# A change to a kernel

A Trainium2 kernel in raw Bass. Each change is traced through the code before it is run; then its result is given, and at the end why.

## The inputs

From the reference program:

~~~python
kernel_name = 'mk_adj_preln_d4_adj_r2_a3d23a'
~~~

The reference program's inputs, by name, type and shape:

~~~text
x: float32 [1354, 256]
adj: float32 [1354, 1354]
L0_gnn_W_sa: float32 [256, 256]
L0_gnn_a_sa: float32 [1, 512]
L0_gnn_W_gcnb: float32 [256, 256]
L0_gnn_b_gcnb: float32 [256]
L0_gnn_Wa: float32 [1, 512]
L0_gnn_ba: float32 [1]
L0_gnn_Wb: float32 [1, 512]
L0_gnn_bb: float32 [1]
L1_gnn_W: float32 [4, 64, 64]
L1_gnn_V: float32 [4, 2, 64, 1]
L1_gnn_enc_bn_gamma: float32 [256]
L1_gnn_enc_bn_beta: float32 [256]
L1_gnn_enc_mlp_W: float32 [256, 256]
L1_gnn_enc_mlp_b: float32 [256]
L1_gnn_enc_mlp_bn_gamma: float32 [256]
L1_gnn_enc_mlp_bn_beta: float32 [256]
L1_gnn_dec_mlp_W: float32 [256, 256]
L1_gnn_dec_mlp_b: float32 [256]
L1_gnn_dec_mlp_bn_gamma: float32 [256]
L1_gnn_dec_mlp_bn_beta: float32 [256]
L2_gnn_W: float32 [256, 256]
L2_gnn_b: float32 [256]
L3_gnn_weight: float32 [256, 256]
L3_gnn_bias: float32 [256]
~~~

## The kernel

This version passes the check below. Parts that the changes do not touch are left out, as marked.

~~~python
from contextlib import ExitStack
import concourse.bass as bass
from concourse import mybir
F32 = mybir.dt.float32
F16 = mybir.dt.float16
ALU = mybir.AluOpType
ACT = mybir.ActivationFunctionType
AX_X = mybir.AxisListType.X
ds = bass.ds
P = 128
LN_EPS = 1e-5
BN_EPS = 1e-6
# ... lines 13 to 15 left out
def gnn_stack(nc, x_in, adj_t, weights, blocks, cols, rows, out):
    N = out.shape[0]
    D = out.shape[1]
    T = -(-N // P)
    NP = T * P
    W = adj_t.shape[1]
    NC = 3
    C = W // NC
    LAST = N - (T - 1) * P
    F = D // P
    H = 4
# ... lines 27 to 29 left out
    (W_SA, W_SA_T, MLP_E, MLP_D, W_L2, W_L3) = range(6)
    (W_BD, W_BD_T) = range(2)
    (E_G, E_B, EM_B, EM_G, EM_BB, DM_B, DM_G, DM_BB) = range(8)
    R_GCNB, R_L2B, R_L3B, R_BA = 0, D, 2 * D, 3 * D
    NR = 3 * D + 2
    with ExitStack() as ctx:
        def sb(name, width, dt=F32):
            return ctx.enter_context(nc.sbuf_tensor("sb_" + name, [P, width], dt))
        def sem(name):
            return ctx.enter_context(nc.semaphore(name))
        at = sb("adj_t", T * W, F16)
# ... lines 41 to 45 left out
        s_acc = shared[:, T * D:T * D + NP]
        d_acc = shared[:, T * D + NP:T * D + NP + NP // 2].bitcast(F16)
        back = shared[:, 0:RING * W]
        ht = sb("ht", F * NP)
        ga = sb("ga", F * NP)
        gb = sb("gb", F * NP)
        rinv = sb("rinv", F * NP)
        frow = sb("frow", H * W)
# ... lines 54 to 61 left out
        rowv = sb("rowv", NR)
# ... lines 63 to 67 left out
        c1 = sb("c1", F * 8)
        f2 = sb("f2", H * T)
        ident = sb("ident", P)
        ones = sb("ones", P)
        ones16 = sb("ones16", 2, F16)
# ... lines 73 to 82 left out
        nodev = sb("nodev", 16 * T)
        bnst = sb("bnst", F * NC * 6)
        bnag = sb("bnag", F * 2)
        bnv = sb("bnv", F * 4)
# ... lines 87 to 97 stand in the diff
        spill = nc.dram_tensor("spill", [2 * T * P, W], F32, kind="Internal").ap()
        def fm(a, width=NP):
            return a[:, :].rearrange("p (f n) -> p f n", f=F)
        def chunks(a, f=0, width=NP):
            return a[:, f * width:f * width + W].rearrange("p (c n) -> p c n", c=NC)
        adj_ld = [sem(f"adj_loaded{j}") for j in range(T)]
# ... lines 104 to 109 stand in the diff
        consts = sem("consts_ready")
        stats_done = sem("stats_done")
        x_done = sem("x_done")
        lnvar = sem("ln_var")
        lnpow = sem("ln_pow")
        h_done = sem("h_done")
        h16_hi = sem("h_high_part")
        h16_done = sem("h16_done")
        tr_done = sem("transposed")
        tr_copied = sem("transposes_copied")
        dve_own = sem("dve_own")
        act_own = sem("act_own")
        pool_own = sem("pool_own")
        c0_mm, c0_copied, r3_mm, r3_copied, srow_mm, srow_copied = (
            sem("c0_mm"), sem("c0_copied"), sem("r3_mm"), sem("r3_copied"), sem("srow_mm"), sem("srow_copied"))
        cb_ready = sem("cb_ready")
        agg_done, agg_copied = sem("aggregated"), sem("aggregate_copied")
        tile_arg, tile_tanh, tile_exp, tile_masked, tile_used, tile_summed = (
            sem("tile_arg"), sem("tile_tanh"), sem("tile_exp"), sem("tile_masked"), sem("tile_used"), sem("tile_summed"))
# ... lines 129 to 136 stand in the diff
            sem("normalised"), sem("proj_mm"), sem("bn_var"), sem("bn_pow"), sem("bn_cols"), sem("affine_done"),
            sem("mlp_mm"), sem("mlp_min"), sem("mlp_act"), sem("mlp_sum"))
        sim_mm, sim_exp, nrm_done, nrm_pow, hn_done, hn_copied = (
            sem("sim_mm"), sem("sim_exp"), sem("norm_done"), sem("norm_pow"), sem("hn_done"), sem("hn_copied"))
        out_stored = sem("out_stored")
        f2_mm, f2_copied, c1_mm, dec_ready, hn_mm, hi_done, sq_done, bias_done, s3_mm = (
            sem("f2_mm"), sem("f2_copied"), sem("c1_mm"), sem("dec_ready"), sem("hn_mm"), sem("hi_done"),
            sem("sq_done"), sem("bias_done"), sem("s3_mm"))
# ... lines 145 to 147 left out
        landing = ([ring[:, k * W:(k + 1) * W] for k in range(RING)] + [tt[:, k * W:(k + 1) * W] for k in range(3)]
                   + [a[:, f * NP:f * NP + W] for a in (rinv, gb, ga) for f in range(F)])[:T]
        xb = shared[:, 0:T * D]
        PL = [(t, min(t + 6, T)) for t in range(0, T, 6)]
        saved, ring_saved, loaded = [sem("saved0"), sem("saved1")], sem("ring_saved"), [sem("loaded0"), sem("loaded1")]
        misc_mm, misc_read, frow_ready, rbc_ready, norm_dec = (
# ... lines 154 to 160 stand in the diff
        N0, NE, ND, N3 = T, H * T, 2 * T, T
        B0, BE, BD, B3 = 0, N0, N0 + NE, N0 + NE + ND
        block = ctx.enter_context(nc.Block())
        @block.sync
        def _(sp):
            for k in range(3):
                a, b = X_CUTS[k], X_CUTS[k + 1]
                sp.dma_start(x[:, a * D:b * D].rearrange("p (t d) -> p t d", d=D),
                             x_in[a * P:b * P, :].rearrange("(t p) d -> p t d", p=P)).then_inc(x_ld[k], 16)
            def load_w(dst, src, s):
                sp.dma_start(dst.rearrange("p (f n) -> p f n", f=F),
                             src.rearrange("(f p) n -> p f n", p=P)).then_inc(s, 16)
# ... lines 173 to 176 left out
            for j in range(T):
                sp.dma_start(landing[j], adj_t[j * P:(j + 1) * P, :]).then_inc(adj_ld[j], 16)
                if j == 1:
                    sp.dma_start(rowv[:, :], rows.partition_broadcast(P)).then_inc(w0_loaded, 16)
# ... lines 181 to 188 left out
            sp.sem_inc(ring_saved, BE)
            k = 0
            for hd in range(H):
                if hd % 2:
                    with sp.Fori(0, T) as j:
                        sp.wait_ge(tile_masked, BE + hd * T + j + 1)
                        sp.sem_inc(ring_saved, 1)
                    continue
                for j in range(T):
                    slot = (BE + hd * T + j) % RING
                    sp.wait_ge(tile_masked, BE + hd * T + j + 1)
                    sp.dma_start(spill[k * P:(k + 1) * P, :], ring[:, slot * W:(slot + 1) * W])\
                      .then_inc(saved[k % 2], 16)
                    if j:
                        sp.wait_ge(saved[(k - 1) % 2], 16 * ((k - 1) // 2 + 1))
                        sp.sem_inc(ring_saved, 1)
                    k += 1
                sp.wait_ge(saved[(k - 1) % 2], 16 * ((k - 1) // 2 + 1))
                sp.sem_inc(ring_saved, 1)
            for k in range(2 * T):
                if k >= 2:
                    sp.wait_ge(loaded[k % 2], 16 * (k // 2))
                if k >= RING:
                    sp.wait_ge(tile_used, BD + k - RING + 1)
# ... lines 213 to 219 stand in the diff
            sp.wait_ge(out_stored, 32)
        @block.gpsimd
        def _(pool):
            own = [0]
            def link(ins):
                own[0] += 1
                ins.then_inc(pool_own, 1)
                pool.wait_ge(pool_own, own[0])
# ... lines 228 to 232 left out
            pool.affine_select(out=epsv[:, T - 1:T], in_=epsv[:, T - 1:T], compare_op=ALU.is_ge, fill=0.0,
                               base=LAST - 1, pattern=[[0, 1]], channel_multiplier=-1).then_inc(consts, 1)
            pool.memset(ones[:, :], 1.0).then_inc(consts, 1)
            pool.memset(ones16[:, :], 1.0).then_inc(consts, 1)
            pool.memset(mhalf[:, :], -0.5).then_inc(consts, 1)
            for a, v in ((ga, 0.0), (gb, 0.0), (rinv, 1.0)):
                pool.memset(fm(a)[:, :, W:NP], v).then_inc(consts, 1)
# ... lines 240 to 242 left out
            def norm_power(layer):
                pool.wait_ge(lnvar, layer + 1)
                link(pool.tensor_tensor(rstd[:, :], lnt[:, 4 * T:5 * T], mhalf[:, :], ALU.pow))
                pool.tensor_tensor(nmr[:, :], lnt[:, 5 * T:6 * T], rstd[:, :], ALU.mult).then_inc(lnpow, 1)
# ... lines 247 to 310 left out
        def _(act):
            act.preload_act_table(ACT.Exp)
            act.wait_ge(consts, NCONST)
            def norm_apply(layer):
                act.wait_ge(lnpow, layer + 1)
                for t in range(T):
                    act.activation(h[:, t * D:(t + 1) * D], x[:, t * D:(t + 1) * D], ACT.Relu, bias=nmr[:, t:t + 1],
                                   scale=rstd[:, t:t + 1]).then_inc(h_done, 1)
            def copy_aggregate(done, count, dst):
                act.wait_ge(done, count)
                act.activation(chunks(dst), ps[:, 0:NC, 0:C], ACT.Copy).then_inc(agg_copied, 1)
            norm_apply(0)
            for k, (a, b) in enumerate(PL):
                act.wait_ge(h_done, b)
                act.activation(h_hi[:, a * D:b * D], h[:, a * D:b * D], ACT.Copy).then_inc(h16_hi, 1)
            for j in range(CD, T):
                if j == CD + 3:
                    act.wait_ge(srow_mm, 1)
                    act.activation(chunks(frow, 0, W), ps[:, 2:2 + NC, 0:C], ACT.Copy).then_inc(srow_copied, 1)
                act.wait_ge(adj_ld[j], 16)
                act.activation(at[:, j * W:(j + 1) * W], landing[j], ACT.Copy).then_inc(cast_act, 1)
            act.wait_ge(r3_copied, 4)
            def score_exp(j):
                act.wait_ge(tile_arg, j + 1)
                act.wait_ge(r3_copied, 4)
                act.activation(ring[:, ds((j % RING) * W, W)], tt[:, ds((j % 2) * W, W)], ACT.Exp,
                               bias=srt[:, ds(j, 1)], scale=-1.0).then_inc(tile_exp, 1)
# ... lines 338 to 341 left out
            act.wait_ge(xb_added, 2 * T)
            act.activation(gates, gates, ACT.Tanh, scale=0.5).then_inc(gate_tanh, 1)
            with act.Fori(0, T) as t:
                act.wait_ge(gate_attn, 1)
                act.activation(xb[:, ds(t * D, D)], xb[:, ds(t * D, D)], ACT.Copy,
                               scale=attn[:, ds(t + T, 1)]).then_inc(xb_scaled, 1)
            with act.Fori(RING, T) as j:
                act.wait_ge(tile_used, j - RING + 1)
# ... lines 350 to 360 stand in the diff
                               bias=f2[:, ds(head_of(m) * T + node_of(m), 1)], scale=0.5).then_inc(tile_tanh, 1)
            def exp(base, m):
                act.wait_ge(tile_tanh, base - BE + m + 1)
                act.wait_ge(tile_used, base + m - RING + 1)
                act.wait_ge(ring_saved, BE + NE if base == BD else base + m - RING + 1)
# ... lines 366 to 377 stand in the diff
                act.wait_ge(bn_cols, F * k + 1)
                act.activation(chunks(dst), src, ACT.Identity, bias=bnv[:, 2 * F:2 * F + 1],
                               scale=bnv[:, F:F + 1]).then_inc(aff_act, 1)
            def elu_exp_part(n, f, nbias, ready, count):
                e = frow[:, 2 * f * W:(2 * f + 1) * W]
                act.wait_ge(ready, count)
                act.activation(e.rearrange("p (c n) -> p c n", c=NC), ps[:, f * NC:(f + 1) * NC, 0:C], ACT.Relu,
                               bias=nbias, scale=-1.0).then_inc(elu_relu, 1)
                act.wait_ge(elu_relu, n + 1)
                act.activation(e, e, ACT.Exp, scale=-1.0).then_inc(elu_exp, 1)
            by_head = (lambda m: m // T, lambda m: m % T)
# ... lines 389 to 395 stand in the diff
            batch_affine(0, gb, ps[:, 0:NC, 0:C])
            act.wait_ge(ncol_ready, 1)
            for f in range(F):
                elu_exp_part(f, f, ncol[:, f:f + 1], mlp_mm, f + 1)
            batch_affine(1, ht, chunks(ga))
            for r in range(TR):
                act.wait_ge(tr_done, 2 * TR + r + 1)
                k = min(2, T - 2 * r) * D
                act.activation(h[:, 2 * r * D:2 * r * D + k], ps[:, 6 + r % 2, 0:k], ACT.Copy).then_inc(tr_copied, 1)
# ... lines 405 to 413 stand in the diff
                elu_exp_part(2 * F + f, f, ncol[:, 2 * F + f:2 * F + f + 1], mlp_mm, F + f + 1)
            batch_affine(2, ht, chunks(ga))
            norm_apply(2)
            for k, (a, b) in enumerate(PL):
# ... lines 418 to 436 stand in the diff
                               ACT.Copy).then_inc(hi_done, 1)
            with act.Fori(0, T) as j:
                act.wait_ge(tile_used, B3 + j - RING + 1)
                act.wait_ge(tile_summed, 2 * T + 1 + j - RING + 1)
                for c in range(NC):
                    act.wait_ge(sim_mm, NC * j + c + 1)
                    act.wait_ge(hi_done, TR)
                    act.activation(ring[:, ds(((B3 + j) % RING) * W + c * C, C)],
                                   psf[:, ds((6 + (j + c) % 2) * 512, C)], ACT.Exp).then_inc(sim_exp, 1)
            copy_aggregate(tile_used, B3 + T, ga)
        @block.vector
        def _(dve):
            own = [0]
            def link(ins):
                own[0] += 1
                ins.then_inc(dve_own, 1)
                dve.wait_ge(dve_own, own[0])
            def note(ins):
                own[0] += 1
                ins.then_inc(dve_own, 1)
            def row_stats(t):
                dve.bn_stats(stats[:, ds(t * 6, 6)], x[:, ds(t * D, D)]).then_inc(stats_done, 1)
            def norm_stats(layer):
                dve.wait_ge(stats_done, T * (layer + 1))
                s = stats[:, :].rearrange("p (t k) -> p k t", k=6)
                total, diff, m2, d2, var, nmean = (lnt[:, k * T:(k + 1) * T] for k in range(6))
                note(dve.tensor_tensor(total, s[:, 1], s[:, 4], ALU.add))
                note(dve.tensor_tensor(diff, s[:, 1], s[:, 4], ALU.subtract))
                link(dve.tensor_tensor(m2, s[:, 2], s[:, 5], ALU.add))
                note(dve.tensor_tensor(d2, diff, diff, ALU.mult))
                note(dve.tensor_scalar(nmean, total, -0.5, None, ALU.mult))
                link(dve.tensor_scalar(m2, m2, 1.0 / D, LN_EPS, ALU.mult, ALU.add))
                dve.scalar_tensor_tensor(var, d2, 0.25, m2, ALU.mult, ALU.add).then_inc(lnvar, 1)
            def copy_transposes(batch, dst):
                for r in range(TR):
                    dve.wait_ge(tr_done, batch * TR + r + 1)
                    k = min(2, T - 2 * r) * P
                    dve.tensor_copy(fm(dst)[:, :, 2 * r * P:2 * r * P + k],
                                    ps[:, 6 + r % 2, 0:F * 2 * P].rearrange("p (f n) -> p f n", f=F)[:, :, 0:k])\
                       .then_inc(tr_copied, 1)
# ... lines 477 to 482 stand in the diff
                    row_stats(t)
            norm_stats(0)
            def cast(j):
                dve.wait_ge(adj_ld[j], 16)
                dve.tensor_copy(at[:, j * W:(j + 1) * W], landing[j]).then_inc(cast_dve, 1)
# ... lines 488 to 521 left out
            def score_arg(j):
                dve.scalar_tensor_tensor(tt[:, ds((j % 2) * W, W)], frow[:, 0:W], sr99[:, ds(j, 1)],
                                         frow[:, W:2 * W], ALU.add, ALU.max).then_inc(tile_arg, 1)
            def mask(n, j):
                dve.wait_ge(tile_exp, n + 1)
                w = ring[:, ds((n % RING) * W, W)]
                dve.tensor_tensor(w, w, at[:, ds(j * W, W)], ALU.mult).then_inc(tile_masked, 1)
# ... lines 529 to 534 left out
            for t in range(T):
                dve.wait_ge(xb_mm, t + 1)
                dve.tensor_tensor(xb[:, t * D:(t + 1) * D], ps[:, 6 + t % 2, 0:D], rowv[:, R_GCNB:R_GCNB + D],
                                  ALU.add).then_inc(xb_added, 1)
                dve.tensor_tensor(gates.rearrange("p (k t) -> p t k", k=2)[:, t], ps[:, 6 + t % 2, D:DG],
                                  gab.rearrange("p (k t) -> p t k", k=2)[:, t], ALU.add).then_inc(xb_added, 1)
            dve.wait_ge(gate_tanh, 1)
            dve.tensor_scalar(attn, gates, 0.5, 0.5, ALU.mult, ALU.add).then_inc(gate_attn, 1)
# ... lines 543 to 546 left out
            link(dve.tensor_scalar(x[:, :], x[:, :], 0.5, None, ALU.add))
            copy_aggregate(tile_used, B0 + T, gb)
            dve.wait_ge(sums_mm, 1)
            link(dve.tensor_scalar(rs, ps[:, 6, 2 * T:3 * T], L0_EPS, None, ALU.add))
# ... lines 551 to 581 stand in the diff
            for hd in range(H):
                dve.tensor_scalar(cb[:, hd * P:(hd + 1) * P], ones[:, :],
                                  c1[:, (hd // 2) * 8 + 2 * hd:(hd // 2) * 8 + 2 * hd + 1], None, ALU.mult)\
# ... lines 585 to 593 left out
            dve.sem_inc(ncol_ready, 1)
            copy_transposes(1, ht)
            def misc(*name):
                u = MISC.index(name)
                dve.wait_ge(misc_mm, u + 1)
                return 6 + u % 2
            def copy_frow(hd):
                for c in range(NC):
                    b = misc("frow", hd, c)
                    a = hd * W + c * C
# ... lines 604 to 616 stand in the diff
            def copy_head(hd):
                b, pr = hd % 2, hd // 2
                mine, other = b * DH, (1 - b) * DH
                banks = ps[:, b * NC:(b + 1) * NC, 0:C]
                dve.wait_ge(tile_used, BE + (hd + 1) * T)
                dve.tensor_scalar(chunks(rinv, pr)[mine:mine + DH], banks[other:other + DH], 0.25, None,
                                  ALU.max).then_inc(head_copied, 1)
                if hd < H - 1:
                    dve.tensor_copy(chunks(ga, pr)[mine:mine + DH], banks[mine:mine + DH]).then_inc(head_copied, 1)
            def invert(pr):
                b = misc("sums", pr)
                link(dve.reciprocal(rcol[:, :], ps[:, b, 0:2 * T]))
                dve.sem_inc(misc_read, 1)
                dve.tensor_copy(rbc.rearrange("p (k d) -> p k d", d=DH),
                                rcol[:, :].unsqueeze(2).to_broadcast([P, 2 * T, DH])).then_inc(rbc_ready, 1)
            def normalise(pr):
                for c in range(NC):
# ... lines 634 to 636 left out
                    note(dve.tensor_copy(rinv[:, a:a + w], ps[:, b, 0:w]))
                    dve.tensor_tensor(ga[:, a:a + w], ga[:, a:a + w], ps[:, b, 0:w], ALU.mult)\
                       .then_inc(norm_ready, 1)
                    dve.wait_ge(norm_ready, NC * pr + c + 1)
                    dve.sem_inc(misc_read, 1)
            for hd in range(H):
                first = BE + hd * T
# ... lines 644 to 649 stand in the diff
                if hd == 2:
                    invert(0)
                masks(first, 5, 9)
# ... lines 653 to 655 left out
            def batch_stats(k, f, src, gamma, beta):
# ... lines 657 to 662 left out
                dve.tensor_scalar(rs_, var, BN_EPS, None, ALU.add).then_inc(bn_var, 1)
# ... lines 664 to 667 left out
            def batch_affine(k, dst, src):
                dve.wait_ge(bn_cols, F * k + 2)
                dve.tensor_scalar(chunks(dst, 1), src, bnv[:, F + 1:F + 2], bnv[:, 2 * F + 1:2 * F + 2],
                                  ALU.mult, ALU.add).then_inc(aff_dve, 1)
# ... lines 672 to 702 left out
            def average(q):
                dve.wait_ge(tile_used, BD + T * (q + 1))
                dve.tensor_tensor(chunks(ga, q), ps[:, q * NC:(q + 1) * NC, 0:C], chunks(rinv, q),
                                  ALU.mult).then_inc(norm_dec, 1)
            masks(BD, 0, T)
            masks(BD + T, 0, 3)
            average(0)
# ... lines 710 to 715 stand in the diff
            for f in range(F):
                elu(2 * F + f, f, 1, gb, ga, mlp_sum)
                dve.wait_ge(mlp_sum, F + f + 1)
                batch_stats(2, f, in_ga(f), DM_G, DM_BB)
            batch_affine(2, ht, chunks(ga, 1))
            for r in range(TR):
                dve.wait_ge(tr_done, 3 * TR + r + 1)
                a, b = 2 * r * D, min(2 * r + 2, T) * D
                dve.tensor_tensor(x[:, a:b], x[:, a:b], ps[:, 6 + r % 2, 0:b - a], ALU.add).then_inc(tr_copied, 1)
                if r:
                    dve.wait_ge(tr_copied, 3 * TR + r)
                    row_stats(2 * r - 2)
                    row_stats(2 * r - 1)
            dve.wait_ge(tr_copied, 4 * TR)
            for t in range(2 * TR - 2, T):
# ... lines 731 to 753 stand in the diff
                   .then_inc(sq_done, 1)
# ... lines 755 to 760 stand in the diff
                   .then_inc(hn_done, 1)
            for r in range(TR):
                dve.wait_ge(hi_done, r + 1)
                k = min(2, T - 2 * r)
                hi = fm(h_hi)[:, :, 2 * r * P:(2 * r + k) * P]
                dve.tensor_tensor(fm(h_lo)[:, :, 2 * r * P:(2 * r + k) * P],
                                  ps[:, 6 + r % 2, 0:F * 2 * P].rearrange("p (f n) -> p f n", f=F)[:, :, 0:k * P],
                                  hi, ALU.subtract).then_inc(tr_copied, 1)
# ... lines 769 to 774 stand in the diff
                dve.scalar_tensor_tensor(w, at[:, ds(j * W, W)], epsv[:, ds(j, 1)], w, ALU.add, ALU.mult)\
                   .then_inc(tile_masked, 1)
            dve.wait_ge(s3_mm, 1)
            link(dve.tensor_scalar(rs, ps[:, 6, 0:T], 1e-30, None, ALU.max))
            link(dve.reciprocal(rs, rs))
# ... lines 780 to 786 stand in the diff
                last.then_inc(np_done, 1)
        @block.tensor
        def _(pe):
            pe.wait_ge(consts, NCONST)
            def weight(i, f):
                return wt[:, (i * F + f) * D:(i * F + f + 1) * D]
            def to_feature_major(batch, src, ready, base, every=1):
                for r in range(TR):
                    pe.wait_ge(ready, base + min(2 * r + 2, T))
                    if r >= 2:
                        pe.wait_ge(tr_copied, batch * TR + r - 1)
                    for f in range(F):
                        for u in range(min(2, T - 2 * r)):
                            a = (2 * r + u) * D + f * P
                            last = pe.transpose(ps[:, 6 + r % 2, f * 2 * P + u * P:f * 2 * P + (u + 1) * P],
                                                src[:, a:a + P], ident[:, :])
                    last.then_inc(tr_done, 1)
# ... lines 804 to 811 stand in the diff
                        for f in range(F):
                            a = f * NP + (2 * r + u) * P
                            last = pe.transpose(ps[:, 6 + r % 2, u * D + f * P:u * D + (f + 1) * P],
                                                src[:, a:a + P], ident[:, :])
                    last.then_inc(tr_done, 1)
            def node_product(dst, src, t, rhs, n):
                for f in range(F):
                    last = pe.matmul(dst, src[:, f * NP + t * P:f * NP + (t + 1) * P], rhs(f)[:, 0:n],
                                     start=f == 0, stop=f == F - 1)
                return last
# ... lines 822 to 874 left out
            def sum_partitions(k, acc, column):
                for t in range(T):
                    last = pe.matmul(ps[:, 6, k * T + t:k * T + t + 1], acc[:, t * P:(t + 1) * P], column,
                                     start=True, stop=True)
                return last
            pe.wait_ge(wl0_loaded, 16 * NWL0)
            pe.wait_ge(r3_copied, 4)
            for t in range(T):
                if t >= 2:
                    pe.wait_ge(xb_added, 2 * (t - 1))
                node_product(ps[:, 6 + t % 2, 0:DG], ga, t, lambda f: wg[:, f * DG:(f + 1) * DG], DG)\
# ... lines 886 to 888 left out
            with pe.Fori(1, T - 2, 2) as j:
                tile(j, 1, False, False)
# ... lines 891 to 906 stand in the diff
                last = pe.matmul(ps[:, 0, pr * 8:pr * 8 + 8], wbd[:, (W_BD_T * F + pr) * P:(W_BD_T * F + pr + 1) * P],
                                 vb[:, pr * 8:(pr + 1) * 8], start=True, stop=True)
            last.then_inc(c1_mm, 1)
            to_feature_major(1, h, h_done, T)
            pe.wait_ge(cb_ready, F + H)
            pe.wait_ge(tr_copied, 2 * TR)
            def misc(*name):
                u = MISC.index(name)
                if u >= 2:
                    pe.wait_ge(misc_read, u - 1)
                return 6 + u % 2
            def make_frow(hd):
                pr = hd // 2
                for c in range(NC):
                    b = misc("frow", hd, c)
# ... lines 922 to 932 stand in the diff
                for t in range(T):
                    last = pe.matmul(ps[:, b, 2 * t:2 * t + 2], rinv[:, pr * NP + t * P:pr * NP + (t + 1) * P],
                                     pick[:, :], start=True, stop=True)
                last.then_inc(misc_mm, 1)
            def spread_inverse(pr):
                pe.wait_ge(rbc_ready, pr + 1)
                for c in range(NC):
# ... lines 940 to 943 left out
                    last.then_inc(misc_mm, 1)
            for hd in range(H):
# ... lines 946 to 948 left out
                def enc_tile(j, par, start, stop):
                    n = hd * T + j
                    pe.wait_ge(vs_ready, T + n + 1)
                    pe.wait_ge(tile_masked, BE + n + 1)
                    for c in range(NC):
                        last = pe.matmul(ps[:, b * NC + c, 0:C], vs[:, (b * 2 + par) * P:(b * 2 + par + 1) * P],
                                         ring[:, ds(((BE + n) % RING) * W + c * C, C)], start=start, stop=stop)
                    return last.then_inc(tile_used, 1)
                s = (hd * T) % 2
# ... lines 958 to 963 stand in the diff
                if hd == 2:
                    gather_sums(0)
                with pe.Fori(5, T - 2, 2) as j:
# ... lines 967 to 983 left out
            pe.wait_ge(head_copied, 2 * (H - 1))
# ... lines 985 to 999 left out
            for pr in range(2):
                def dec_tile(j, u, start, stop):
# ... lines 1002 to 1004 left out
                    pe.wait_ge(tile_masked, BD + n + 1)
# ... lines 1006 to 1026 left out
            mlp_part(MLP_D, 1, 0).then_inc(mlp_mm, 1)
            mlp_part(MLP_D, 0, 1)
            mlp_part(MLP_D, 1, 1).then_inc(mlp_mm, 1)
# ... lines 1030 to 1053 stand in the diff
                        pe.wait_ge(sim_exp, NC * j + c - 1)
                    else:
                        pe.wait_ge(sim_exp, NC * j + 1)
# ... lines 1057 to 1063 stand in the diff
                    last.then_inc(sim_mm, 1)
            def similarity_first():
                for c in range(NC):
# ... lines 1067 to 1085 left out
            tile(T - 1, 0, False, True)
            pe.wait_ge(tile_summed, 3 * T + 1)
            for t in range(T):
# ... lines 1089 to 1095 stand in the diff
    from concourse.bass_utils import run_bass_kernel_spmd
    a = {k: np.ascontiguousarray(v) for k, v in inputs.items()}
    n, d = a["x"].shape
    tiles = -(-n // P)
    width = -(-n // 3) * 3
    heads, dh = a["L1_gnn_W"].shape[:2]
    def zeros(*shape):
# ... lines 1103 to 1137 left out
~~~

## The check

Each version is built for the chip and then run in the instruction-level simulator with its race detector on. The run must end, and the outputs must be finite and agree with the reference within bounds. A version can fail by a data race, a semaphore race, a deadlock, NaN or inf, wrong values, a read of memory that it has not written, or a refusal by the build. The simulator fills memory that was never written with NaN and refuses most reads of bytes that still belong to an earlier tile. The race detector takes semaphore waits and drains, with what follows from them, as order. Queue order serves between TensorE's matmuls and transposes, except in the row-tile case below; on another engine it does not order a compute instruction's write after an earlier compute instruction's read, whatever the distance. It also counts as data races, when nothing orders them, two engines on one PSUM bank and 32-partition quadrant, reads included; two matmuls from different row tiles of one tiling mode into one bank and quadrant; and two Pool instructions in which different Q7 cores both read or both write the same 16 partitions, the cores being counted from each operand's start partition. A wait on an engine's compute instruction covers its earlier compute instructions. Most reads of SBUF or PSUM bytes last written under another tensor's name are refused, padding included.

## Change 1, to the kernel above

~~~diff
--- before.py
+++ after.py
@@ -87,11 +87,13 @@
         e_t = sb("e_t", 2 * D)
         cb = e_t
         e_q = sb("e_q", 2 * D)
+        e_pair = (e_t, e_q)
         ps = ctx.enter_context(nc.psum_tensor("ps", [P, 8, 512], F32))
-        gab, gates, attn, rs, ca, dinv, dmax, dinv1, srt, sr99, n2, nsum = (
+        gab, gates, attn, rs, ca, dinv, dmax, deg1, srt, sr99, n2, nsum, ndeg1 = (
             nodev[:, 0:2 * T], nodev[:, 2 * T:4 * T], nodev[:, 4 * T:6 * T], nodev[:, 6 * T:7 * T],
             nodev[:, 7 * T:8 * T], nodev[:, 8 * T:9 * T], nodev[:, 9 * T:10 * T], nodev[:, 10 * T:11 * T],
-            nodev[:, 11 * T:12 * T], nodev[:, 12 * T:13 * T], nodev[:, 13 * T:14 * T], nodev[:, 14 * T:15 * T])
+            nodev[:, 11 * T:12 * T], nodev[:, 12 * T:13 * T], nodev[:, 13 * T:14 * T], nodev[:, 14 * T:15 * T],
+            nodev[:, 15 * T:16 * T])
         psf = ps[:, :, :].rearrange("p b n -> p (b n)")
         TR = -(-T // 2)
         NCONST = 9
@@ -104,6 +106,7 @@
         cast_dve, cast_act = sem("adj_cast_by_vector"), sem("adj_cast_by_scalar")
         x_ld = [sem(f"x_loaded{k}") for k in range(3)]
         accs_zero = sem("accs_zero")
+        diag_added, diag_removed = sem("diagonal_added"), sem("diagonal_removed")
         xb_mm, xb_added, xb_scaled, sums_mm = sem("xb_mm"), sem("xb_added"), sem("xb_scaled"), sem("sums_mm")
         w_loaded = sem("w_loaded")
         w0_loaded, wl0_loaded = sem("w0_loaded"), sem("w_l0_loaded")
@@ -129,8 +132,8 @@
         vs_ready = sem("values_ready")
         gate_mm, gate_sum, gate_tanh, gate_attn, dinv_ready = (
             sem("gate_mm"), sem("gate_sum"), sem("gate_tanh"), sem("gate_attn"), sem("dinv_ready"))
-        np_mm, np_scaled, np_mixed, np_act, np_done = (
-            sem("node_product"), sem("node_scaled"), sem("node_mixed"), sem("node_act"), sem("node_done"))
+        np_mm, np_mixed, np_act, np_done = (
+            sem("node_product"), sem("node_mixed"), sem("node_act"), sem("node_done"))
         f_mm, f_even_copied, f_odd_copied = sem("f_mm"), sem("f_even_copied"), sem("f_odd_copied")
         head_copied = sem("head_copied")
         norm_ready, proj_mm, bn_var, bn_pow, bn_cols, aff_done, mlp_mm, mlp_min, mlp_act, mlp_sum = (
@@ -154,7 +157,9 @@
             sem("misc_mm"), sem("misc_read"), sem("frow_ready"), sem("rbc_ready"), sem("norm_dec"))
         num_copied, elu_relu, elu_exp, aff_act, aff_dve, ncol_ready = (
             sem("num_copied"), sem("elu_relu"), sem("elu_exp"), sem("aff_act"), sem("aff_dve"), sem("ncol_ready"))
-        MISC = ([("frow", 0, c) for c in range(NC)] + [("f2",)] + [("frow", 1, c) for c in range(NC)]
+        F2_PARTS = ((0, 0, 2), (0, 2, T), (1, 0, T))
+        MISC = ([("f2", 0)] + [("frow", 0, c) for c in range(NC)] + [("f2", 1)]
+                + [("frow", 1, c) for c in range(NC)] + [("f2", 2)]
                 + [("frow", 2, c) for c in range(NC)] + [("frow", 3, c) for c in range(NC)]
                 + [("sums", 0)] + [("spread", 0, c) for c in range(NC)]
                 + [("sums", 1)] + [("spread", 1, c) for c in range(NC)])
@@ -213,7 +218,7 @@
                 slot = k % RING
                 sp.dma_start(back[:, slot * W:(slot + 1) * W], spill[k * P:(k + 1) * P, :])\
                   .then_inc(loaded[k % 2], 16)
-            sp.wait_ge(np_done, 3 * T)
+            sp.wait_ge(np_done, 2 * TR + T)
             sp.dma_start(out[0:(T - 1) * P, :].rearrange("(t p) d -> p t d", p=P),
                          x[:, 0:(T - 1) * D].rearrange("p (t d) -> p t d", d=D)).then_inc(out_stored, 16)
             sp.dma_start(out[(T - 1) * P:N, :], x[0:LAST, (T - 1) * D:T * D]).then_inc(out_stored, 16)
@@ -350,11 +355,10 @@
                 act.wait_ge(tile_summed, T + j - RING + 1)
                 score_exp(j)
             copy_aggregate(tile_used, B0 + T, gb)
-            with act.Fori(0, T) as t:
-                act.wait_ge(np_mixed, t + 1)
-                act.wait_ge(gate_attn, 1)
-                act.activation(e_t[:, ds((t % 2) * D, D)], e_t[:, ds((t % 2) * D, D)], ACT.Tanh,
-                               scale=0.5).then_inc(np_act, 1)
+            for r in range(TR):
+                act.wait_ge(np_mixed, min(2 * r + 2, T))
+                e = e_pair[r % 2][:, 0:min(2, T - 2 * r) * D]
+                act.activation(e, e, ACT.Tanh, scale=0.5).then_inc(np_act, 1)
             norm_apply(1)
             def tanh(base, m, head_of, node_of):
                 act.activation(tt[:, ds((m % 3) * W, W)], frow[:, ds(head_of(m) * W, W)], ACT.Tanh,
@@ -366,12 +370,12 @@
                 act.wait_ge(f2_copied, 1)
                 act.activation(ring[:, ds(((base + m) % RING) * W, W)], tt[:, ds((m % 3) * W, W)], ACT.Exp,
                                scale=0.5).then_inc(tile_exp, 1)
-            def tiles(base, a, b, head_of, node_of):
+            def tiles(base, a, b, head_of, node_of, f2_parts):
                 with act.Fori(a, b) as m:
                     act.wait_ge(tile_exp, base + m - 1)
                     if base == BE:
                         act.wait_ge(frow_ready, NC * ((m + 1) // T) + NC)
-                    act.wait_ge(f2_copied, 1)
+                    act.wait_ge(f2_copied, f2_parts)
                     tanh(base, m + 1, head_of, node_of)
                     exp(base, m)
             def batch_affine(k, dst, src):
@@ -389,7 +393,9 @@
             act.wait_ge(frow_ready, NC)
             act.wait_ge(f2_copied, 1)
             tanh(BE, 0, *by_head)
-            tiles(BE, 0, NE - 1, *by_head)
+            tiles(BE, 0, 1, *by_head, 1)
+            tiles(BE, 1, 2 * T - 1, *by_head, 2)
+            tiles(BE, 2 * T - 1, NE - 1, *by_head, 3)
             exp(BE, NE - 1)
             act.wait_ge(tile_used, BE + NE)
             act.activation(chunks(ga, 1)[DH:P], ps[DH:P, NC:2 * NC, 0:C], ACT.Copy).then_inc(num_copied, 1)
@@ -405,9 +411,9 @@
             odd_heads = (lambda m: 2 * (m // T) + 1, lambda m: m % T)
             SPLIT = T + 6
             tanh(BD, 0, *odd_heads)
-            tiles(BD, 0, SPLIT, *odd_heads)
+            tiles(BD, 0, SPLIT, *odd_heads, 3)
             elu_exp_part(F, 0, 0.0, proj_mm, F + 1)
-            tiles(BD, SPLIT, ND - 1, *odd_heads)
+            tiles(BD, SPLIT, ND - 1, *odd_heads, 3)
             exp(BD, ND - 1)
             elu_exp_part(F + 1, 1, 0.0, proj_mm, F + 2)
             for f in range(F):
@@ -418,19 +424,13 @@
                 act.wait_ge(h_done, 2 * T + b)
                 act.activation(h_hi[:, a * D:b * D], h[:, a * D:b * D], ACT.Copy).then_inc(h16_hi, 1)
             copy_aggregate(agg_done, 2, ga)
-            with act.Fori(0, T) as t:
-                act.wait_ge(np_mm, T + t + 1)
-                act.wait_ge(np_mixed, T + t - 1)
-                act.wait_ge(dinv_ready, 1)
-                act.activation(e_q[:, ds((t % 2) * D, D)], psf[:, ds((t % 2) * 1024, D)], ACT.Copy,
-                               scale=dinv1[:, ds(t, 1)]).then_inc(np_scaled, 1)
             norm_apply(3)
             with act.Fori(0, T) as t:
                 act.wait_ge(hn_mm, t + 1)
-                act.wait_ge(tr_copied, 6 * TR)
+                act.wait_ge(tr_copied, 5 * TR)
                 act.activation(h[:, ds(t * D, D)], psf[:, ds((t % 2) * 512, D)], ACT.Copy).then_inc(hn_copied, 1)
             for r in range(TR):
-                act.wait_ge(tr_done, 6 * TR + r + 1)
+                act.wait_ge(tr_done, 5 * TR + r + 1)
                 k = min(2, T - 2 * r)
                 act.activation(fm(h_hi)[:, :, 2 * r * P:(2 * r + k) * P],
                                ps[:, 6 + r % 2, 0:F * 2 * P].rearrange("p (f n) -> p f n", f=F)[:, :, 0:k * P],
@@ -477,6 +477,11 @@
             def copy_aggregate(done, count, dst):
                 dve.wait_ge(done, count)
                 dve.tensor_copy(chunks(dst, 1), ps[:, NC:2 * NC, 0:C]).then_inc(agg_copied, 1)
+            def on_diagonal(values, done):
+                for j in range(T):
+                    d = at[:, j * W + j * P:j * W + min((j + 1) * P, W)]
+                    dve.scalar_tensor_tensor(d, ident[:, 0:d.shape[1]], values[:, j:j + 1], d, ALU.mult,
+                                             ALU.add).then_inc(done, 1)
             for k in range(3):
                 dve.wait_ge(x_ld[k], 16)
                 for t in range(X_CUTS[k], X_CUTS[k + 1]):
@@ -551,31 +556,35 @@
             link(dve.reciprocal(rs, rs))
             link(dve.tensor_tensor(ca, attn[:, 0:T], rs, ALU.mult))
             dve.wait_ge(xb_scaled, T)
-            def l0_mix(t):
-                dve.wait_ge(np_mm, t + 1)
-                dve.wait_ge(xb_scaled, T)
-                dve.scalar_tensor_tensor(e_t[:, ds((t % 2) * D, D)], psf[:, ds((t % 4) * 512, D)],
-                                         ca[:, ds(t, 1)], xb[:, ds(t * D, D)], ALU.mult, ALU.add)\
-                   .then_inc(np_mixed, 1)
-            def l0_add(t):
-                dve.wait_ge(np_act, t + 1)
-                dve.scalar_tensor_tensor(x[:, ds(t * D, D)], e_t[:, ds((t % 2) * D, D)], 0.5,
-                                         x[:, ds(t * D, D)], ALU.mult, ALU.add).then_inc(np_done, 1)
+            def l0_mix(r):
+                dve.wait_ge(np_mm, r + 1)
+                for u in range(min(2, T - 2 * r)):
+                    t = 2 * r + u
+                    dve.scalar_tensor_tensor(e_pair[r % 2][:, u * D:(u + 1) * D], ps[:, r % 4, u * D:(u + 1) * D],
+                                             ca[:, t:t + 1], xb[:, t * D:(t + 1) * D], ALU.mult, ALU.add)\
+                       .then_inc(np_mixed, 1)
+            def round_stats(r):
+                for t in range(2 * r, min(2 * r + 2, T)):
+                    row_stats(t)
             l0_mix(0)
-            l0_mix(1)
-            l0_add(0)
-            with dve.Fori(1, T - 1) as t:
-                dve.wait_ge(np_done, t)
-                l0_mix(t + 1)
-                row_stats(t - 1)
-                l0_add(t)
-            l0_add(T - 1)
+            for r in range(TR):
+                if r:
+                    dve.wait_ge(np_done, r)
+                if r + 1 < TR:
+                    l0_mix(r + 1)
+                if r:
+                    round_stats(r - 1)
+                a, k = 2 * r * D, min(2, T - 2 * r) * D
+                dve.wait_ge(np_act, r + 1)
+                dve.scalar_tensor_tensor(x[:, a:a + k], e_pair[r % 2][:, 0:k], 0.5, x[:, a:a + k], ALU.mult,
+                                         ALU.add).then_inc(np_done, 1)
             link(dve.tensor_scalar(dmax, ps[:, 6, 3 * T:4 * T], 1.0, None, ALU.max))
             link(dve.reciprocal(dinv, dmax))
-            dve.tensor_scalar(dinv1, dinv, 1.0, None, ALU.add).then_inc(dinv_ready, 1)
-            dve.wait_ge(np_done, T)
-            for t in (T - 2, T - 1):
-                row_stats(t)
+            note(dve.tensor_scalar(deg1, dmax, 1.0, None, ALU.add))
+            link(dve.tensor_scalar(ndeg1, dmax, -1.0, -1.0, ALU.mult, ALU.add))
+            dve.sem_inc(dinv_ready, 1)
+            dve.wait_ge(np_done, TR)
+            round_stats(TR - 1)
             norm_stats(1)
             dve.wait_ge(c1_mm, 1)
             link(dve.tensor_copy(c1[:, :], ps[:, 0, 0:F * 8]))
@@ -604,13 +613,17 @@
                     dve.tensor_copy(frow[:, a:a + C], ps[:, b, 0:C]).then_inc(frow_ready, 1)
                     dve.wait_ge(frow_ready, NC * hd + c + 1)
                     dve.sem_inc(misc_read, 1)
+            def copy_f2(k):
+                pr, t0, t1 = F2_PARTS[k]
+                b = misc("f2", k)
+                dve.tensor_scalar(f2[:, 2 * pr * T:2 * (pr + 1) * T].rearrange("p (h t) -> p h t", h=2)[:, :, t0:t1],
+                                  ps[:, b, 0:4 * (t1 - t0)].rearrange("p (t h s) -> p s h t", h=2, s=2)[:, 1],
+                                  0.5, None, ALU.mult).then_inc(f2_copied, 1)
+                dve.wait_ge(f2_copied, k + 1)
+                dve.sem_inc(misc_read, 1)
+            copy_f2(0)
             copy_frow(0)
-            b = misc("f2")
-            dve.tensor_scalar(f2[:, :].rearrange("p (h t) -> p h t", h=H),
-                              ps[:, b, 0:8 * T].rearrange("p (t h s) -> p s h t", t=T, h=H)[:, 1],
-                              0.5, None, ALU.mult).then_inc(f2_copied, 1)
-            dve.wait_ge(f2_copied, 1)
-            dve.sem_inc(misc_read, 1)
+            copy_f2(1)
             def masks(first, j0, j1):
                 with dve.Fori(j0, j1) as j:
                     mask(first + j, j)
@@ -644,6 +657,8 @@
                 masks(first, 0, 3)
                 if hd < H - 1:
                     copy_frow(hd + 1)
+                if hd == 0:
+                    copy_f2(2)
                 if hd:
                     copy_head(hd - 1)
                 masks(first, 3, 5)
@@ -710,6 +725,7 @@
             masks(BD + T, 3, 7)
             elu(F, 0, 0, None, gb, dec_ready)
             masks(BD + T, 7, T)
+            on_diagonal(deg1, diag_added)
             average(1)
             elu(F + 1, 1, 0, None, gb, dec_ready)
             dve.wait_ge(dec_ready, F)
@@ -731,23 +747,29 @@
                 row_stats(t)
             norm_stats(2)
             low_parts(1)
+            copy_aggregate(agg_done, 2, ga)
+            def l2_scale(r):
+                dve.wait_ge(np_mm, TR + r + 1)
+                for u in range(min(2, T - 2 * r)):
+                    dve.scalar_tensor_tensor(e_pair[r % 2][:, u * D:(u + 1) * D], ps[:, r % 4, u * D:(u + 1) * D],
+                                             dinv[:, 2 * r + u:2 * r + u + 1], rowv[:, R_L2B:R_L2B + D], ALU.mult,
+                                             ALU.add).then_inc(np_mixed, 1)
+            l2_scale(0)
+            for r in range(TR):
+                if r:
+                    dve.wait_ge(np_done, TR + r)
+                if r + 1 < TR:
+                    l2_scale(r + 1)
+                if r:
+                    round_stats(r - 1)
+                a, k = 2 * r * D, min(2, T - 2 * r) * D
+                dve.wait_ge(np_mixed, T + min(2 * r + 2, T))
+                dve.scalar_tensor_tensor(x[:, a:a + k], e_pair[r % 2][:, 0:k], 0.0, x[:, a:a + k], ALU.max,
+                                         ALU.add).then_inc(np_done, 1)
+            dve.wait_ge(np_done, 2 * TR)
+            round_stats(TR - 1)
+            norm_stats(3)
             copy_transposes(4, ht)
-            copy_aggregate(agg_done, 2, ga)
-            with dve.Fori(0, T) as t:
-                o = e_t[:, ds((t % 2) * D, D)]
-                dve.wait_ge(np_scaled, t + 1)
-                dve.scalar_tensor_tensor(o, psf[:, ds((t % 2) * 1024 + 512, D)], dinv[:, ds(t, 1)],
-                                         e_q[:, ds((t % 2) * D, D)], ALU.mult, ALU.add).then_inc(np_mixed, 1)
-                dve.wait_ge(np_mixed, T + t + 1)
-                dve.tensor_tensor(o, o, rowv[:, R_L2B:R_L2B + D], ALU.add).then_inc(np_act, 1)
-                dve.wait_ge(np_act, T + t + 1)
-                dve.scalar_tensor_tensor(x[:, ds(t * D, D)], o, 0.0, x[:, ds(t * D, D)], ALU.max, ALU.add)\
-                   .then_inc(np_done, 1)
-                dve.wait_ge(np_done, T + t + 1)
-                dve.wait_ge(dinv_ready, 1)
-                row_stats(t)
-            norm_stats(3)
-            copy_transposes(5, ht)
             with dve.Fori(0, T) as t:
                 dve.wait_ge(hn_copied, t + 1)
                 dve.tensor_tensor(gb[:, ds(t * D, D)], h[:, ds(t * D, D)], h[:, ds(t * D, D)], ALU.mult)\
@@ -755,6 +777,9 @@
             dve.wait_ge(sq_done, T)
             link(dve.tensor_reduce(n2, gb[:, 0:T * D].rearrange("p (t d) -> p t d", t=T), AX_X, ALU.add))
             dve.tensor_scalar(n2, n2, NORM_EPS * NORM_EPS, None, ALU.max).then_inc(nrm_done, 1)
+            dve.wait_ge(agg_done, 2)
+            dve.wait_ge(diag_added, T)
+            on_diagonal(ndeg1, diag_removed)
             dve.wait_ge(nrm_pow, 1)
             with dve.Fori(0, T) as t:
                 dve.tensor_scalar(ga[:, ds(t * D, D)], h[:, ds(t * D, D)], nsum[:, ds(t, 1)], None, ALU.mult)\
@@ -769,6 +794,7 @@
             with dve.Fori(0, T) as t:
                 dve.tensor_tensor(x[:, ds(t * D, D)], x[:, ds(t * D, D)], rowv[:, R_L3B:R_L3B + D], ALU.add)\
                    .then_inc(bias_done, 1)
+            dve.wait_ge(diag_removed, T)
             with dve.Fori(0, T) as j:
                 dve.wait_ge(sim_exp, NC * j + NC)
                 w = ring[:, ds(((B3 + j) % RING) * W, W)]
@@ -780,7 +806,7 @@
             copy_aggregate(tile_used, B3 + T, ga)
             dve.wait_ge(bias_done, T)
             for t in range(T):
-                dve.wait_ge(tr_done, 7 * TR + t // 2 + 1)
+                dve.wait_ge(tr_done, 6 * TR + t // 2 + 1)
                 a = (t % 2) * D
                 last = dve.scalar_tensor_tensor(x[:, t * D:(t + 1) * D], ps[:, 6 + (t // 2) % 2, a:a + D],
                                                 rs[:, t:t + 1], x[:, t * D:(t + 1) * D], ALU.mult, ALU.add)
@@ -804,8 +830,8 @@
             def to_node_major(batch, src):
                 for r in range(TR):
                     if r >= 2:
-                        if batch == 7:
-                            pe.wait_ge(np_done, 2 * T + 2 * (r - 1))
+                        if batch == 6:
+                            pe.wait_ge(np_done, 2 * TR + 2 * (r - 1))
                         else:
                             pe.wait_ge(tr_copied, batch * TR + r - 1)
                     for u in range(min(2, T - 2 * r)):
@@ -891,16 +917,19 @@
                 tile(j + 1, 0, False, False)
             tile(T - 2, 1, False, False)
             tile(T - 1, 0, False, True)
+            def node_products(src, i, read_before):
+                for r in range(TR):
+                    if r >= 4:
+                        pe.wait_ge(np_mixed, read_before + 2 * (r - 3))
+                    for u in range(min(2, T - 2 * r)):
+                        last = node_product(ps[:, r % 4, u * D:(u + 1) * D], src, 2 * r + u, lambda f: weight(i, f), D)
+                    last.then_inc(np_mm, 1)
+            pe.wait_ge(tile_summed, 2 * T)
+            pe.wait_ge(xb_added, 2 * T)
+            sum_partitions(2, s_acc, ones[:, 0:1])
+            sum_partitions(3, d_acc, ones16[:, 0:1]).then_inc(sums_mm, 1)
             pe.wait_ge(agg_copied, 4)
-            for t in range(T):
-                if t == 2:
-                    pe.wait_ge(tile_summed, 2 * T)
-                    pe.wait_ge(xb_added, 2 * T)
-                    sum_partitions(2, s_acc, ones[:, 0:1])
-                    sum_partitions(3, d_acc, ones16[:, 0:1]).then_inc(sums_mm, 1)
-                if t >= 4:
-                    pe.wait_ge(np_mixed, t - 3)
-                node_product(ps[:, t % 4, 0:D], gb, t, lambda f: weight(W_SA, f), D).then_inc(np_mm, 1)
+            node_products(gb, W_SA, 0)
             pe.wait_ge(w_loaded, 16 * NWR)
             pe.wait_ge(np_mixed, T)
             for pr in range(F):
@@ -922,11 +951,16 @@
                     pe.matmul(ps[:, b, 0:C], cb[:, hd * P:(hd + 1) * P],
                               ht[:, pr * NP + c * C:pr * NP + (c + 1) * C], start=True, stop=True)\
                       .then_inc(misc_mm, 1)
+            def make_f2(k):
+                pr, t0, t1 = F2_PARTS[k]
+                b = misc("f2", k)
+                for t in range(t0, t1):
+                    last = pe.matmul(ps[:, b, 4 * (t - t0):4 * (t - t0 + 1)], ht[:, pr * NP + t * P:pr * NP + (t + 1) * P],
+                                     c1[:, pr * 12:pr * 12 + 4], start=True, stop=True)
+                last.then_inc(misc_mm, 1)
+            make_f2(0)
             make_frow(0)
-            b = misc("f2")
-            for t in range(T):
-                last = node_product(ps[:, b, 8 * t:8 * t + 8], ht, t, lambda f: c1[:, f * 8:(f + 1) * 8], 8)
-            last.then_inc(misc_mm, 1)
+            make_f2(1)
             def gather_sums(pr):
                 pe.wait_ge(head_copied, 4 * pr + 4 if pr == 0 else 2 * H - 1)
                 b = misc("sums", pr)
@@ -958,6 +992,8 @@
                 enc_tile(0, s, True, False)
                 if hd < H - 1:
                     make_frow(hd + 1)
+                if hd == 0:
+                    make_f2(2)
                 with pe.Fori(1, 5, 2) as j:
                     enc_tile(j, 1 - s, False, False)
                     enc_tile(j + 1, s, False, False)
@@ -1030,24 +1066,19 @@
             pe.wait_ge(aff_act, 3)
             pe.wait_ge(aff_dve, 3)
             to_node_major(3, ht)
-            to_feature_major(4, h, h_done, 2 * T)
             pe.wait_ge(h16_done, 2 * len(PL))
+            pe.wait_ge(diag_added, T)
             aggregate(2)
             pe.wait_ge(agg_copied, 6)
+            node_products(ga, W_L2, T)
+            to_feature_major(4, h, h_done, 3 * T)
             pe.wait_ge(tr_copied, 5 * TR)
-            for t in range(T):
-                if t >= 2:
-                    pe.wait_ge(np_mixed, T + t - 1)
-                node_product(ps[:, 2 * (t % 2), 0:D], ht, t, lambda f: weight(W_L2, f), D)
-                node_product(ps[:, 2 * (t % 2) + 1, 0:D], ga, t, lambda f: weight(W_L2, f), D).then_inc(np_mm, 1)
-            to_feature_major(5, h, h_done, 3 * T)
-            pe.wait_ge(tr_copied, 6 * TR)
             for t in range(T):
                 if t >= 2:
                     pe.wait_ge(hn_copied, t - 1)
                 node_product(ps[:, t % 2, 0:D], ht, t, lambda f: weight(W_L3, f), D).then_inc(hn_mm, 1)
-            to_feature_major(6, ga, hn_done, 0)
-            pe.wait_ge(tr_copied, 7 * TR)
+            to_feature_major(5, ga, hn_done, 0)
+            pe.wait_ge(tr_copied, 6 * TR)
             def similarity(j):
                 for c in range(NC):
                     if c < 2:
@@ -1057,7 +1088,7 @@
                     pairs = [(a, b, f) for a, b in ((h_hi, h_hi), (h_hi, h_lo), (h_lo, h_hi)) for f in range(F)]
                     for k, (a, b, f) in enumerate(pairs):
                         if k == 0:
-                            pe.wait_ge(tr_copied, 7 * TR)
+                            pe.wait_ge(tr_copied, 6 * TR)
                         last = pe.matmul(psf[:, ds((6 + (j + c) % 2) * 512, C)], a[:, ds(f * NP + j * P, P)],
                                          b[:, f * NP + c * C:f * NP + (c + 1) * C], start=k == 0,
                                          stop=k == len(pairs) - 1)
@@ -1089,7 +1120,7 @@
                 last = pe.matmul(ps[:, 6, t:t + 1], s_acc[:, t * P:(t + 1) * P], ones[:, 0:1], start=True, stop=True)
             last.then_inc(s3_mm, 1)
             pe.wait_ge(agg_copied, 8)
-            to_node_major(7, ga)
+            to_node_major(6, ga)
 def kernel(**inputs):
     import numpy as np
     import concourse.bacc as bacc
~~~

### Trace

1. Hunks in order.
- Setup: `e_pair=(e_t,e_q)`. `dinv1` becomes `deg1`, `ndeg1` takes `nodev[15T:16T]`, semaphores `diag_added`/`diag_removed` are new, `np_scaled` goes.
- `F2_PARTS`, and `MISC` with three f2 entries.
- SP: the output waits `np_done` at 2TR+T.
- ACT: L0 tanh per pair of tiles, `tiles(..., f2_parts)`, the L2 scaling loop removed, `tr_copied`/`tr_done` thresholds down one batch.
- DVE: `on_diagonal` on `at`; L0 by rounds on banks 0-3; `copy_f2`; a diagonal add after the last decoder masks; L2 by rounds; a diagonal removal before the similarity stage.
- PE: `sum_partitions` first, `node_products`, `make_f2`, batch 4 transposes dropped, batches 5 to 7 renumbered 4 to 6.

2. Space and names. `nodev` is 16T wide and `ndeg1` ends at 16T, so it is in bounds. `deg1` is written by a `note`d op and `ndeg1` by a `link`ed one after it, whose wait covers both. `on_diagonal` therefore reads landed scalars.

3. L0 on PE. Does `ps[:, r % 4, u * D:(u + 1) * D]` fit a bank? With D=256 (F=2, as `F * 2 * P` in one bank needs), two tiles fill 512 fp32. The second tile's `start` clears the bank's bits after the first tile's group is complete; the Trainium skill's PSUM page says bits, not data, are cleared, so the first result stays. For r=4 the wait is `np_mixed >= 2`: both reads of bank 0 in round 0. For r=5 it is 4. Sums now run before `agg_copied`, but only in bank 6, behind `tile_summed` 2T and `xb_added` 2T.

4. L0 on DVE and ACT. Trip r=0: `l0_mix(0)` fills e_t, `l0_mix(1)` fills e_q, then `np_act >= 1` and the add increments `np_done` to 1. Trip r=1: `np_done >= 1` precedes `l0_mix(2)` into e_t, so the write follows the read by the add. Last trip r=TR-1: no mix, one tile if T is odd, ACT waits `np_mixed` at min(2r+2,T)=T. `round_stats(r-1)` follows `np_done >= r`. Removed waits: `xb_scaled` still stands once above, and `gate_attn` is not needed by this tanh. The chain closes.

5. f2 parts. `c1` columns used by cb are 0,2,12,14 for heads 0 to 3, so `c1[:, pr*12:pr*12+4]` gives 0:4 and 12:16, inside F*8=16. The `(t h s)` view with s=1 gives h by t, matching the f2 slice. Orders: `MISC` is f2 0 (u=0), frow 0 (1-3), f2 1 (4), frow 1 (5-7), f2 2 (8), frow 2. PE issues `make_f2(0)`, `make_frow(0)`, `make_f2(1)`, then in head 0 `make_frow(1)`, `make_f2(2)`; DVE copies in the same order. Each `misc` on PE waits `misc_read >= u-1`, always reached by a copy two places back.

6. ACT reads of f2. m=0 issues tanh(1), pair 0, t=1: part 0 covers t 0 and 1. m=1 to 2T-2 reaches tanh(2T-1), head 1: parts 0 and 1, wait 2. m=2T-1 issues tanh(2T), head 2: wait 3. DVE masks 0 to 2 need tanh up to 3, hence `copy_f2(1)`, issued before them, so no cycle forms.

7. The algebra of the diagonal. Before: (A h)W·dinv + hW(1+dinv). Now (A + (dmax+1)I)h W·dinv, equal since dmax·dinv=1. Block `at[:, j*W+j*P : ...]` holds column jP+p in partition p; the last block is cut at W and `ident` is cut likewise. If `adj_t` holds small integers, the fp16 sums are exact and the removal restores them.

8. Accesses to `at` around the addition. The lines are
`masks(BD + T, 7, T)` / `on_diagonal(deg1, diag_added)` / `average(1)`.
Each mask reads `at[:, ds(j * W, W)]` through `dve.tensor_tensor(w, w, at..., ALU.mult).then_inc(tile_masked, 1)`. `on_diagonal` writes `d`, a piece of the same rows, on the same engine. What orders the write at j=T-1 after the mask's read at j=T-1?

9. `on_diagonal` contains no wait. `masks` is a bare `Fori` over `mask`, with no wait after it. The last wait DVE makes is `tile_exp >= BD+2T`, inside the last mask, before that mask reads. It comes from ACT's exp, which waited `tile_used >= base+m-RING+1` with m=2T-1, which means tiles up to 2T-1-RING were used and so masked. Masks for j from T-RING to T-1 are thus not covered, the last one on any RING.

10. Could another chain cover them? The elu call stands before masks 7 to T, so any self-wait in its unprinted body covers only j up to 6. `average(1)`, whose `tile_used >= BD+2T` would cover every mask, comes after the writes. `diag_added` is awaited only later. Queue order remains, and the check states that off TensorE it does not order a compute instruction's write after an earlier compute instruction's read at any distance. The suspicion stands: a write after read on `at`, for at least the block j=T-1.

11. The later accesses. PE waits `diag_added >= T` before `aggregate(2)`. The removal waits `agg_done >= 2` and `diag_added`, and the similarity loop waits `diag_removed >= T`. These are ordered.

12. L2 rounds. `l2_scale` waits `np_mm >= TR+r+1`; PE reuses bank 0 after `np_mixed >= T+2`; the relu-add waits `np_mixed >= T+min(2r+2,T)`; e_pair reuse waits `np_done >= TR+r`. Totals: `np_done` is 2TR after L2, then one per tile to 2TR+T, matching SP and `2 * TR + 2 * (r - 1)`. Batches 4 and 5 give `tr_copied` 5TR and 6TR, matching the new thresholds.

13. Weighing. Counts, banks and arithmetic hold. The single gap is the diagonal write over rows that the last decoder masks read with no semaphore between, present on every schedule. Values would probably be right, so the race detector should report first: a data race on `at`.

Verdict before the run: it fails with a data race (chance of passing: 24 in 100).

### Result

The version failed with a data race.

~~~text
RaceCondition: Single-core race (core 0)
WRITE(sb_adj_t) without proper synchronization with prior op READ(sb_adj_t) which is DVE instruction #285, but this WRITE is only synchronized with DVE instructions through #283.
Prior Instruction I-2274 : DVE TensorTensor out=[dt.float32@sb_ring_set:R[DVE_tmp_2283][[5424, 128], [1, 1356]]] in=[dt.float32@sb_ring_set:R[DVE_tmp_2283][[5424, 128], [1, 1356]], dt.float16@sb_adj_t_set:R[DVE_tmp_2289][[14916, 128], [1, 1356]]] op=AluOpType.mult  update:S[tile_masked]++1
Current Instruction I-2300 : DVE TensorScalarPtr out=[dt.float16@sb_adj_t_set+10388:[[14916, 128], [1, 128]]] in=[dt.float32@sb_ident_set:[[128, 128], [1, 128]], dt.float32@sb_nodev_set+117:[[176, 128], [1, 1]], dt.float16@sb_adj_t_set+10388:[[14916, 128], [1, 128]]] op0=AluOpType.mult reverse0=False op1=AluOpType.add reverse1=False apply_transpose=False is_tensor_scalar_addr=False is_scalar_tensor_tensor=True is_tensor_tensor_scan=False negate_second_output=False  update:S[diagonal_added]++1
~~~

## Trying a fix

Steps 8 to 10 found this. With T=11 and W=1356, offset 10388 is 7*W+7*128: `on_diagonal` at j=7, with `deg1` at 117. The prior `TensorTensor` is a last-head mask; RING=4 leaves j=7 to 10 uncovered. Vector must await `tile_masked` at BD+2T first.

~~~diff
--- before.py
+++ after.py
@@ -726,4 +726,5 @@
             elu(F, 0, 0, None, gb, dec_ready)
             masks(BD + T, 7, T)
+            dve.wait_ge(tile_masked, BD + 2 * T)
             on_diagonal(deg1, diag_added)
             average(1)
~~~

The count BD+2T is T+4T+2T, or 77, reached exactly by the last decoder mask, so every mask read of `at` precedes the first diagonal write. All increments awaited come from earlier Vector instructions, so no cycle forms. The removal already waits for `agg_done` and `diag_added`, and the similarity loop for `diag_removed`. The remaining risk is a later fault in the L2 rounds or in left-out lines that the first message hid. Chance of passing: 85 in 100.

The patched version passed the check.

The patched version passed, so the added order is enough and no second fault showed under this check; it was not run on a chip. The wait cures the fault: the order it adds comes from the masks' own completions. It holds blocks 0 to 6 too, which were already ordered. The count of 77 takes in the first layer's T masks, whose calls stand in left-out lines; the printed waits of SP and TensorE on `tile_masked` count from the same base.

## Why change 1 failed

The cause is the one told in steps 8 to 10. Before the change, the printed lines write `at` only in the casts, before any mask reads it, so these masks needed no later order.

On a chip harm is unlikely (not run): the skill calls VectorE's queue strict FIFO, and other Vector instructions lie between each mask and its write. Between two instructions of VectorE without a semaphore, the skill measured wrong data only for reads after writes.

The trace in hindsight. The forecast was right, and by the real cause: steps 8 to 10 decided it. Step 10 rested on the unprinted body of `elu` but bounded it by its position, and step 9 needed no value of RING. Step 7's claim of exact fp16 sums was conditional on small integers.

To carry over. When a change adds a compute instruction's write to a buffer that earlier compute instructions of the same engine read, on any engine but TensorE, find which of those reads the waits before the write cover, directly or through the waits of other engines (here through the ring depth); this check does not accept queue order for a write after a read there.
